# A change to a kernel

A Trainium2 kernel in raw Bass. Each change is traced through the code before it is run; then its result is given, and at the end why.

## The inputs

The reference program's inputs, by name, type and shape:

~~~text
x: float32 [8, 256, 128]
ctx_1024: float32 [8, 256, 128]
mask_BxS_ik0: int32 [8, 256]
mask_Bx1x1xS2_ff0: float32 [8, 1, 1, 256]
L0_ffn_W1: float32 [512, 128]
L0_ffn_b1: float32 [512]
L0_ffn_W2: float32 [128, 512]
L0_ffn_b2: float32 [128]
L1_xattn_Wq: float32 [128, 1024]
L1_xattn_Wkv: float32 [128, 2048]
L1_xattn_Wout: float32 [1024, 128]
L1_xattn_bout: float32 [128]
L1_ffn_bn_gamma: float32 [128]
L1_ffn_bn_beta: float32 [128]
L1_ffn_w_q: float32 [2048, 128]
L1_ffn_keys_p: float32 [8, 32, 2, 128]
L1_ffn_down: float32 [8192, 128]
L1_ffn_up: float32 [8192, 128]
L2_xattn_Wq: float32 [128, 128]
L2_xattn_bq: float32 [128]
L2_xattn_Wk: float32 [128, 128]
L2_xattn_bk: float32 [128]
L2_xattn_Wv: float32 [128, 128]
L2_xattn_bv: float32 [128]
L2_xattn_Wo: float32 [128, 128]
L2_xattn_bo: float32 [128]
L2_ffn_w_red: float32 [128, 16]
L2_ffn_wg: float32 [8, 16]
L2_ffn_W1: float32 [8, 128, 256]
L2_ffn_b1: float32 [8, 256]
L2_ffn_W2: float32 [8, 256, 128]
L2_ffn_b2: float32 [8, 128]
L3_xattn_Wq: float32 [128, 1024]
L3_xattn_Wk: float32 [128, 1024]
L3_xattn_Wv: float32 [128, 1024]
L3_xattn_Wo: float32 [1024, 128]
L3_ffn_gate_w: float32 [8, 128]
L3_ffn_we_gate: float32 [8, 128, 128]
L3_ffn_we_up: float32 [8, 128, 128]
L3_ffn_we_down: float32 [8, 128, 128]
L3_ffn_ws_gate: float32 [256, 128]
L3_ffn_ws_up: float32 [256, 128]
L3_ffn_ws_down: float32 [128, 256]
~~~

## The kernel

This version passes the check below. Parts that the changes do not touch are left out, as marked.

~~~python
from contextlib import ExitStack
import concourse.bass as bass
from concourse import mybir
from concourse.alu_op_type import AluOpType as ALU
ACT = mybir.ActivationFunctionType
AX = mybir.AxisListType.X
F32 = mybir.dt.float32
BF16 = mybir.dt.bfloat16
I32 = mybir.dt.int32
U32 = mybir.dt.uint32
P = 128
D = 128
BATCH, SEQ = 8, 256
TOKENS = BATCH * SEQ
TILES = TOKENS // P
TPB = SEQ // P
# ... lines 17 to 21 left out
GROUPS = TOKENS // GROUP
# ... lines 23 to 30 left out
LAYERS = ["raw", "ffn0", "rows", "ffn1", "bias", "ffn2", "keys", "ffn3"]
# ... lines 32 to 39 left out
        self.after = dict(base, ctx=base["ctx"] + BATCH, xn=base["xn"] + TPB * BATCH, ln=base["ln"] + BATCH,
                          stat=base["stat"] + 7 * BATCH, stages=base["stages"] + 1)
# ... lines 42 to 45 left out
        self.after = dict(base, ctx=base["ctx"] + (BATCH if kind == "raw" else 0), xn=base["xn"] + TPB * BATCH, ln=base["ln"] + BATCH,
                          stat=base["stat"] + 7 * BATCH, stages=base["stages"] + 1)
# ... lines 48 to 53 left out
def build(nc, w, out, layers):
    with ExitStack() as ctx:
        def sb(name, shape, dt=F32):
            return ctx.enter_context(nc.sbuf_tensor("sb_" + name, shape, dt))
        def sem(name):
            return ctx.enter_context(nc.semaphore(name))
        x = sb("x", [P, TILES, D])
        xn_all = sb("xn_all", [P, TILES, D])
        xnT_all = sb("xnT_all", [P, TOKENS])
        ident = sb("ident", [P, P])
        identB = sb("identB", [P, P], BF16)
        triB = sb("triB", [P, 2, P], BF16)
        onesB = sb("onesB", [P, P], BF16)
# ... lines 67 to 84 left out
        both = sb("both", [P, 4096])
# ... lines 86 to 96 left out
        halves = xnT_all[:].rearrange("p (a n) -> p a n", a=2)
# ... lines 98 to 123 left out
        psum = ctx.enter_context(nc.psum_tensor("bank", [P, 8 * GROUP], F32))
        bank = [psum[:, i * GROUP:(i + 1) * GROUP] for i in range(8)]
# ... lines 126 to 180 left out
        S = dict(
            x=x, xn_all=xn_all, xnT_all=xnT_all, ident=ident, identB=identB, bank=bank, psum=psum, outT=outT, QT=QT, OT=OT,
            both=both, KM=KM, VP=VP, stats=stats, mv=mv, veps=veps, vbits=vbits, rstd=rstd,
            onesB=onesB, w_in=w_in, const_in=const_in, stat_step=stat_step,
# ... lines 185 to 189 left out
        for kind in kinds[:layers]:
# ... lines 191 to 194 left out
            else:
                plan.append(Narrow(kind, now, ("raw", "bias").index(kind)))
# ... lines 197 to 204 left out
        S["routed_x"] = nc.dram_tensor("routed_x", [ROWS, D], F32).ap()
        S["routed_out"] = nc.dram_tensor("routed_out", [SLOTS * P, D], F32).ap()
# ... lines 207 to 211 left out
        weights = {"rows": (WQ1, WK1, WV1, WO1), "keys": (WQ3, WK3, WV3, WO3), "bias": (WQ2, WK2, WV2, WO2)}
        @block.sync
        def _(sp):
            sp.dma_start(x[:, 0:TPB, :], w["x"][:, 0:TPB, :]).then_inc(x_in, 16)
            sp.dma_start(ctxT_in[:], ctxT_v[:, 0:SEQ]).then_inc(ctx_in, 16)
            for dst, name in ((headmask, "headmask"), (ident, "ident"), (identB, "identB"), (triB, "triB")):
# ... lines 218 to 222 left out
            layer_weights = (
                ("rows", ((WQ1, "WQ1"), (WK1, "WK1"), (WV1, "WV1"), (WO1, "WO1"), (bo1, "bo1"))),
                ("ffn1", ()),
                ("bias", ((WQ2, "WQ2"), (WK2, "WK2"), (WV2, "WV2"), (WO2, "WO2"), (bq2, "bq2"),
# ... lines 227 to 231 left out
            for A in layers_attn:
                more = A is not layers_attn[-1]
                if A.kind == "keys":
                    sp.wait_ge(ffn.lnT_done, 3 * GROUPS)
                    sp.dma_start(keymask, w["keymask"].broadcast_to([P, TOKENS])).then_inc(keymask_in, 16)
                if A.kind == "bias":
# ... lines 238 to 243 left out
                with sp.Fori(0, BATCH - 1) as b:
                    sp.wait_ge(ctx_ready, A.ctx + b + 1)
                    sp.dma_start(ctxT_in[:], ctxT_v[:, bass.ts(b + 1, SEQ)]).then_inc(ctx_in, 16)
# ... lines 247 to 252 left out
                if A is layers_attn[0]:
                    for kind, pairs in layer_weights:
                        if kind.startswith("ffn"):
                            ffn.loads(sp, kind)
                        for dst, name in pairs:
                            src = w["bq2" if name == "bq2row" else name]
                            if name in ("bo1", "bo2", "bq2row"):
                                src = src.rearrange("p o -> o p").broadcast_to([P, D])
# ... lines 261 to 279 left out
        def own_queries(m, i):
            flat = XA[:, m % 2, i].rearrange("p s d -> p (s d)")
            return bass.AP(tensor=flat.tensor, offset=flat.offset, ap=[list(flat.ap[0]), [32, 4], [D + 8, 4], [1, 8]])
# ... lines 283 to 289 left out
        def narrow_tensor(pe, A, following):
            WQ, WK, WV, WO = weights.get(A.kind, (None,) * 4)
            biased_kind = A.kind == "bias"
# ... lines 293 to 305 left out
            def ahead_of_all():
                pe.wait_ge(w_in[layer_of[A.kind]], 16 * 9)
                pe.wait_ge(ctx_all_in, 16)
                for n, home in enumerate(AHEAD):
                    pe.matmul(bank[home][:], WK[:], ctx_all[:, n * GROUP:(n + 1) * GROUP],
                              start=True, stop=True).then_inc(pre_done, 1)
                for n, home in enumerate(AHEAD):
                    pe.wait_ge(pre_out, n + 1)
                    for t in range(TPG):
                        last = pe.matmul(bank[home][:, t * P:(t + 1) * P],
# ... lines 316 to 331 left out
            def scores(n, k):
# ... lines 333 to 351 left out
                for r in range(4):
                    if k < 2:
                        diag, tri = bank[r][:].rearrange("p (s n) -> p s n", s=2)[:, :, P:2 * P], triB[:]
                    else:
                        diag, tri = bank[r][:], triB[:, 0:1, :].broadcast_to([P, 4, P])
                    last = pe.matmul(diag, identB[:], tri, start=False, stop=True)
# ... lines 358 to 370 left out
            def turned_scores(b, k):
                at = turned_home(b, k)
                if k == 0:
# ... lines 374 to 380 left out
                    for r in range(4):
                        pe.matmul(bank[4 + r][:], triB[:, 0, :], identB[:].unsqueeze(1).broadcast_to([P, 4, P]),
# ... lines 383 to 391 left out
                else:
# ... lines 393 to 407 left out
                    for r in range(4):
                        diag = bank[at + r][:].rearrange("p (s n) -> p s n", s=2)[:, :, P:2 * P]
                        last = pe.matmul(diag, triB[:, 0, :], identB[:].unsqueeze(1).broadcast_to([P, 2, P]),
# ... lines 411 to 442 left out
            def turn_heads(back, home):
                pe.wait_ge(n_fin, 2 * A.g(back) + 2)
                pe.wait_ge(n_copied, 3 * A.g(BATCH - 1) + 3)
                for i in range(TPB):
                    last = pe.transpose(home[:, SEQ + i * P:SEQ + (i + 1) * P], heads_all[:, TPB * back + i, :],
                                        ident[:])
                last.then_inc(n_ln, 1)
            def last_products(back, home):
                pe.wait_ge(n_xnT, A.g(BATCH) + 1 + back - (BATCH - 3))
                out_product(back, home)
# ... lines 453 to 503 left out
        def narrow_scalar(act, A, following):
            biased_kind = A.kind == "bias"
# ... lines 506 to 518 left out
            def ahead_of_all():
                act.wait_ge(w_in[layer_of[A.kind]], 16 * 9)
                for n, home in enumerate(AHEAD):
                    act.wait_ge(pre_done, n + 1)
                    act.activation(keys_all[:, n * GROUP:(n + 1) * GROUP], bank[home][:], ACT.Identity, bias=bk2[:])\
                       .then_inc(pre_out, 1)
                for n, home in enumerate(AHEAD):
                    act.wait_ge(pre_done, 4 + n + 1)
                    act.activation(values_all[:, TPG * n:TPG * n + TPG, :],
                                   bank[home][:].rearrange("p (t d) -> p t d", t=TPG), ACT.Copy).then_inc(pre_out, 1)
            def queries(m):
# ... lines 530 to 532 left out
                act.activation(QTN[:, m % 2, :], bank[3][:, 0:SEQ], ACT.Identity, bias=bq2[:]).then_inc(n_kq_out, 1)
# ... lines 534 to 557 left out
            def turned_heads(back, home):
                act.wait_ge(n_ln, A.lns(BATCH + back - (BATCH - 3)))
                act.wait_ge(n_out, back)
                act.activation(XO[:, SEQ:2 * SEQ], home[:, SEQ:2 * SEQ], ACT.Copy).then_inc(n_xnT, 1)
# ... lines 562 to 599 left out
        def narrow_vector(dve, A, following):
            biased_kind = A.kind == "bias"
# ... lines 602 to 640 left out
            def reduce_half(n, k, r, src):
# ... lines 642 to 649 left out
                to = bass.AP(tensor=flat.tensor, offset=flat.offset + first, ap=[list(flat.ap[0])] + dims)
                return dve.tensor_reduce(to, src, AX, ALU.max, negate=True)
            def finish(b, half_):
# ... lines 653 to 660 left out
                for s in range(2):
                    last = dve.tensor_tensor(own[:, 2 * half_ + s], src[:, s, :, :, 0:8],
                                             inv[:, s].unsqueeze(3).broadcast_to([P, TPB, 4, 8]), ALU.mult)
# ... lines 664 to 717 left out
            dve.nop().then_inc(stage_done, 1)
        def narrow_pool(pool, A):
            biased_kind = A.kind == "bias"
# ... lines 721 to 762 left out
            def bias_residual(m):
                pool.wait_ge(xn_ready, A.xn + TPB * m + TPB)
                xb = x[:, TPB * m:TPB * m + TPB, :]
                pool.tensor_tensor(xb, xb, bo2[:].unsqueeze(1).broadcast_to([P, TPB, D]), ALU.add).then_inc(n_biased, 1)
# ... lines 767 to 801 left out
        def wide_parts(eng, step):
            for u in range(STEPS):
                step("first", 0, u)
            with eng.Fori(1, BATCH - 1) as b:
# ... lines 806 to 813 left out
        def wide_tensor(pe, A, following):
# ... lines 815 to 902 left out
            def step(part, b, u):
                more, behind = part != "last", part != "first"
# ... lines 905 to 946 left out
        def wide_scalar(act, A, following):
# ... lines 948 to 955 left out
            def exps(b, t, tiles):
                g = pair(b, t)
                for i in tiles:
                    for h in range(2):
                        act.wait_ge(w_neg, 4 * g + 2 * i + h + 1)
                        p = PRW[:, t % 4, h, i, :]
                        last = act.activation(p, p, ACT.Exp, scale=-1.0, bias=wneg[:, t % 4, h, i:i + 1],
# ... lines 963 to 978 left out
            def step(part, b, u):
                more, behind = part != "last", part != "first"
# ... lines 981 to 1005 left out
        def wide_vector(dve, A, following):
            def pair(b, t):
                return A.pairs + PAIRS * b + t
            def penalty(b):
                if A.kind == "rows":
                    dve.tensor_copy(pen[:, 0:TPB], rowpen[:, bass.ds(TPB * b, TPB)]).then_inc(w_pen, 1)
                else:
                    dve.tensor_copy(pen[:], keymask[:, bass.ds(b * SEQ, SEQ)]).then_inc(w_pen, 1)
# ... lines 1014 to 1032 left out
            def add_out(b):
# ... lines 1034 to 1036 left out
                xb = x[:, bass.ds(TPB * b, TPB), :]
                dve.tensor_tensor(xb, bank[7][:, 0:SEQ].rearrange("p (i d) -> p i d", i=TPB), xb, ALU.add)\
                   .then_inc(w_added, 1)
            def maxima(b, t):
# ... lines 1041 to 1049 left out
                for i in range(TPB):
                    mask = pen[:, i:i + 1].broadcast_to([P, SEQ]) if A.kind == "rows" else pen[:]
# ... lines 1052 to 1065 left out
            def step(part, b, u):
                more, behind = part != "last", part != "first"
# ... lines 1068 to 1074 left out
                if A.kind == "keys" and part == "first":
# ... lines 1076 to 1131 left out
            dve.nop().then_inc(stage_done, 1)
        def wide_pool(pool, A):
            def step(part, b, u):
                for t in (2 * u, 2 * u + 1):
                    pool.wait_ge(w_inv, A.pairs + PAIRS * b + t + 1)
                    for i in range(TPB):
                        p = PRW[:, t % 4, :, i, :]
                        pool.tensor_tensor(p, p, winv[:, t % 4, :, i:i + 1].broadcast_to([P, 2, SEQ]),
                                           ALU.mult).then_inc(w_norm, 1)
                if A.kind == "keys" and part == "first":
                    for t in ROUTED_LATER[u + 1]:
                        ffn.gather_routed(pool, t)
                if u == 0 and part != "last":
                    rsqrt(pool, 0, TPB, A.ln + b + 1)
                if u == 1 and A.kind == "rows":
                    pool.wait_ge(xn_ready, A.xn + TPB * b + TPB)
                    xb = x[:, bass.ds(TPB * b, TPB), :]
                    pool.tensor_tensor(xb, xb, bo1[:].unsqueeze(1).broadcast_to([P, TPB, D]), ALU.add)\
# ... lines 1150 to 1154 left out
        def _(pe):
# ... lines 1156 to 1163 left out
        def _(act):
# ... lines 1165 to 1184 left out
        def masks(dve):
            dve.wait_ge(const_in, 16 * 4)
            dve.tensor_reduce(slabmask[:], headmask[:].rearrange("p (r s) -> p s r", s=4), AX, ALU.add)\
               .then_inc(n_masks, 1)
            dve.tensor_reduce(oneat[:], ident[:].rearrange("p (r c) -> p c r", c=32)[:, 0:32:16, :], AX, ALU.add)\
# ... lines 1190 to 1192 left out
        def start_vector(dve, A):
            if A.kind != "bias":
# ... lines 1195 to 1200 left out
        def _(dve):
# ... lines 1202 to 1209 left out
        def rsqrt(pool, lo, hi, ln, rounds=range(NEWTON)):
# ... lines 1211 to 1232 left out
        def _(pool):
# ... lines 1234 to 1246 left out
        self.after = dict(base, xn=base["xn"] + TILES, ln=base["ln"] + norms,
                          stat=base["stat"] + EARLY + 2 * TPB + 6 + (GROUPS + 4 if norms == 3 else 0),
                          stages=base["stages"] + 1)
# ... lines 1250 to 1255 left out
EXPERTS = 8
CAPACITY = 640
SLOTS = TILES + EXPERTS - 1
REGION = TOKENS
ROWS = (EXPERTS - 1) * REGION + SLOTS * P
CHUNK = 4
ROUTED_CHUNKS = (SLOTS + CHUNK - 1) // CHUNK
def feed_forward(nc, ctx, sb, sem, S, w):
    x, xn_all, xnT_all, ident, identB = (S[n] for n in ("x", "xn_all", "xnT_all", "ident", "identB"))
    bank, outT, QT, OT, both, KM, VP = (S[n] for n in ("bank", "outT", "QT", "OT", "both", "KM", "VP"))
    stats, mv, veps, vbits, rstd = (S[n] for n in ("stats", "mv", "veps", "vbits", "rstd"))
    onesB, w_in, const_in, psum = S["onesB"], S["w_in"], S["const_in"], S["psum"]
# ... lines 1268 to 1290 left out
    f1b = sb("f1b", [P, 16])
# ... lines 1292 to 1297 left out
    iota8 = sb("iota8", [P, EXPERTS])
    before = sb("before", [P, P], BF16)
    gt = {n: sb("g_" + n, [P, TILES, EXPERTS]) for n in ("lg", "m8", "e8", "idxf", "oh1", "oh2", "comb", "t1", "pre", "r")}
    idx8 = sb("idx8", [P, TILES, EXPERTS], U32)
    gs = {n: sb("gs_" + n, [P, TILES]) for n in ("z", "zi", "p1", "p2", "den", "di", "w1", "w2")}
    picks = sb("picks", [P, TILES, EXPERTS], BF16)
    routed_x, routed_out, W1ALL = S["routed_x"], S["routed_out"], S["W1ALL"]
    zrow = sb("zrow", [P, D])
    homes, homes_f = sb("homes", [P, TILES], U32), sb("homes_f", [P, TILES])
    places, place_f, first_best = sb("places", [P, TILES], U32), sb("place_f", [P, TILES]), sb("first_best", [P, TILES])
    slot_expert, slot_row = sb("slot_expert", [P, SLOTS], U32), sb("slot_row", [P, SLOTS], U32)
    XS = W1ALL[:, 0:SLOTS * P].rearrange("p (s d) -> p s d", s=SLOTS)
    OG = W1ALL[:, 0:TOKENS].rearrange("p (t d) -> p t d", t=TILES)
# ... lines 1311 to 1316 stand in the diff
    slots_f, steps_f = small[:, 0:24], small[:, 24:40]
    upto = small[:, 40:104].rearrange("p (a b) -> p a b", a=EXPERTS)
    reach = small[:, 104:232].rearrange("p (e k) -> p e k", e=EXPERTS)
    n_tiles, ends, spare = small[:, 232:240], small[:, 240:248], small[:, 248:256]
# ... lines 1321 to 1326 stand in the diff
    absjunk = above
    act_ring = both[:, 0:2048].rearrange("p (r n) -> p r n", r=4)
    gated_ring = both[:, 2048:4096].rearrange("p (r n) -> p r n", r=4)
    shared_u = VP[:].rearrange("p a b c -> p (a b c)")[:, 0:2048].rearrange("p (r n) -> p r n", r=4)
    shared_out = OT[:].rearrange("p (g a) b -> p g (a b)", g=GROUPS)
    abs_ready, abs_sum, scale_ready = sem("abs_ready"), sem("abs_sum"), sem("scale_ready")
    tern_step = sem("tern_step")
    lnT_done, xnT_ready = sem("lnT_done"), sem("xnT_ready")
    up_done = {i: sem(f"up_done{i}") for i in (0, 1, 3)}
# ... lines 1336 to 1343 left out
    top_done, combos_done, best_done = sem("top_done"), sem("combos_done"), sem("best_done")
    sum_ready = sem("sum_ready")
    sig_ready = sem("sig_ready")
    gated_ready = sem("gated_ready")
    wT_done = sem("wT_done")
    mixed = sem("mixed")
    gate_w_step = sem("gate_w_step")
    lg_done = sem("lg_done")
    gate_step = sem("gate_step")
# ... lines 1353 to 1366 stand in the diff
    sh_down, sh_out, sh_added = sem("sh_down"), sem("sh_out"), sem("sh_added")
    class Programs:
        pass
    F = Programs()
    F.lnT_done, F.added, F.WKQ, F.sums = lnT_done, added, WKQ, mixed
    lists = {
        "ffn0": ((W1T, "W1T"), (W2T, "W2T"), (b1c, "b1c"), (b2c, "b2c")),
        "ffn1": ((WKQ, "WKQ"), (keysT, "keysT"), (downT, "downT"), (up, "up"), (gamma, "gamma"), (beta, "beta")),
        "ffn2": ((F2, "F2"), (f1b, "f1b"), (wredT, "wredT"), (wg, "wg"), (iota8, "iota8")),
# ... lines 1376 to 1382 left out
    def weights_in(eng, A):
        eng.wait_ge(w_in[layer_no[A.kind]], 16 * len(lists[A.kind]))
# ... lines 1385 to 1415 left out
    def turn_group(pe, A, g):
        pe.wait_ge(xn_ready, A.xn + TPG * (g + 1))
        home = norm_home(A, g)
        for i in range(TPG):
            last = pe.transpose(home[:, i * P:(i + 1) * P], xn_all[:, TPG * g + i, :], ident[:])
        last.then_inc(lnT_done, 1)
    def copy_group(act, A, g):
        act.wait_ge(lnT_done, GROUPS * A.index + g + 1)
        act.activation(xnT_all[:, g * GROUP:(g + 1) * GROUP], norm_home(A, g)[:], ACT.Copy).then_inc(xnT_ready, 1)
# ... lines 1425 to 1434 left out
    def back_tensor(pe, A, g, home):
        pe.wait_ge(outT_ready[A.index], g + 1)
        pe.wait_ge(added[A.index], g + 1)
        for i in range(TPG):
            last = pe.transpose(home[:, i * P:(i + 1) * P], outT[:, i * P:(i + 1) * P], ident[:])
        last.then_inc(back_done[A.index], 1)
    def add_vector(dve, A, g, home):
# ... lines 1442 to 1444 left out
        xg = x[:, bass.ds(TPG * g, TPG), :]
        dve.tensor_tensor(xg, home[:].rearrange("p (i d) -> p i d", i=TPG), xg, ALU.add).then_inc(added[A.index], 1)
    def known_zero(g):
        return isinstance(g, int) and g == 0
    def groups(eng, body):
        body(0)
        with eng.Fori(1, GROUPS) as g:
            body(g)
    def with_adds(dve, A, home, body, before_last):
        dve.nop().then_inc(added[A.index], 1)
        groups(dve, body)
        before_last()
        add_vector(dve, A, GROUPS - 1, home)
# ... lines 1458 to 1466 left out
    def tensor0(pe, A):
        pe.wait_ge(tern_step, 4)
        pe.wait_ge(xnT_ready, GROUPS - 1)
        for s in range(3):
            pe.matmul(bank[s][:], W1T[:, s * P:(s + 1) * P], xnT_all[:, 0:GROUP],
                      start=True, stop=True).then_inc(up_done[0], 1)
        norm_tensor(pe, A)
        def body(g):
            if known_zero(g):
                pe.wait_ge(xnT_ready, GROUPS * A.index + GROUPS)
            for s in range(4):
# ... lines 1478 to 1481 left out
                pe.matmul(bank[s][:], W1T[:, s * P:(s + 1) * P], xnT_all[:, bass.ts(g, GROUP)],
# ... lines 1483 to 1495 left out
    def scalar0(act, A):
        weights_in(act, A)
        norm_scalar(act, A)
        def body(g):
            for s in range(4):
# ... lines 1501 to 1503 left out
                act.activation(hidden[:, s, :], bank[s][:], ACT.Gelu, bias=b1c[:, s:s + 1]).then_inc(act_ready[0], 1)
# ... lines 1505 to 1507 left out
            act.activation(outT[:], bank[4][:], ACT.Identity, bias=b2c[:]).then_inc(outT_ready[0], 1)
# ... lines 1509 to 1535 left out
    def steps1(eng, step):
# ... lines 1537 to 1539 left out
        with eng.Fori(1, GROUPS - 1) as g:
# ... lines 1541 to 1554 left out
    def tensor1(pe, A):
# ... lines 1556 to 1562 left out
        def lower(i, half_):
            for c in range(4):
                last = pe.matmul(bank[6 + half_][:, c * P:(c + 1) * P],
                                 downT[:, (4 * half_ + c) * P:(4 * half_ + c + 1) * P],
                                 xnT_all[:, bass.ds(i * P, P)], start=True, stop=True)
# ... lines 1568 to 1613 left out
    def tables_ahead(act, A):
# ... lines 1615 to 1617 left out
        src, kind = {"ffn0": (b2c[:], ACT.Gelu), "ffn1": (gamma[:], ACT.Gelu), "ffn2": (f1b[:, 0:1], ACT.Gelu),
                     "ffn3": (SG[:, 0, 0:1], ACT.Silu)}[A.kind]
        act.activation(scratch[:, 5:6], src, kind)
    def scalar1(act, A):
# ... lines 1622 to 1624 left out
        def inputs(first, i, t):
            if first > 1:
                act.wait_ge(sim_done, i - 1)
            act.activation(xbT[:, t % 2, :], xnT_all[:, bass.ds(i * P, P)], ACT.Identity, bias=bn_c[:], scale=bn_a[:])\
# ... lines 1629 to 1665 left out
    def pool1(pool, A):
        def step(first, last_, i, t):
# ... lines 1668 to 1671 left out
            for h in range(PK_HEADS):
# ... lines 1673 to 1677 left out
                pool.tensor_tensor(dst, s[:, h, 0, :].unsqueeze(2).broadcast_to([P, NK, NK]),
                                   s[:, h, 1, :].unsqueeze(1).broadcast_to([P, NK, NK]), ALU.add)\
                    .then_inc(sum_ready, 1)
        steps1(pool, step)
    def vector1(dve, A, before_last):
        norm_vector(dve, A)
        for g in range(GROUPS):
            dve.wait_ge(xnT_ready, GROUPS * A.index + g + 1)
            dve.bn_stats(bnstats[:, g, :], xnT_all[:, g * GROUP:(g + 1) * GROUP]).then_inc(stat_step, 1)
# ... lines 1687 to 1706 left out
        def combine(i, t):
            dve.wait_ge(top_done, 16 * i + 16)
            pair = top[:, t % 2].rearrange("p (h q) k -> p h q k", q=2)
            for lo, hi, n, at in BANDS:
                dst = combos[:, :, at:at + (hi - lo) * n].rearrange("p h (a b) -> p h a b", b=n)
                dve.tensor_tensor(dst, pair[:, :, 0, lo:hi].unsqueeze(3).broadcast_to([P, PK_HEADS, hi - lo, n]),
                                  pair[:, :, 1, 0:n].unsqueeze(2).broadcast_to([P, PK_HEADS, hi - lo, n]), ALU.add)\
# ... lines 1714 to 1727 left out
        def add_tile(i):
            dve.wait_ge(back_done[1], i + 1)
            xi = x[:, bass.ds(i, 1), :].rearrange("p a d -> p (a d)")
# ... lines 1731 to 1762 left out
    def up3(pe, g, n):
# ... lines 1764 to 1767 left out
        pe.matmul(bank[2 * (n % 2)][:], WG[:, n, :], xnT_all[:, bass.ts(g, GROUP)], start=True, stop=True)
        pe.matmul(bank[2 * (n % 2) + 1][:], WU[:, n, :], xnT_all[:, bass.ts(g, GROUP)],
                  start=True, stop=True).then_inc(up_done[3], 1)
    def shared_up(pe, q):
# ... lines 1772 to 1774 left out
        pe.matmul(bank[2 * u][:], SG[:, u, :], xnT_all[:, g * GROUP:(g + 1) * GROUP], start=True, stop=True)
        pe.matmul(bank[2 * u + 1][:], SU[:, u, :], xnT_all[:, g * GROUP:(g + 1) * GROUP],
# ... lines 1777 to 1807 left out
            pool.tensor_tensor(xg, xg, shared_out[:, g, :].rearrange("p (i d) -> p i d", i=TPG), ALU.add)\
                .then_inc(sh_added, 1)
        for q in range(2 * GROUPS):
            product(q)
            if q >= 5 and q % 2 == 1:
                add((q - 5) // 2)
        add(GROUPS - 2)
        add(GROUPS - 1)
    def gate_logits(pe, A, groups_):
        k = A.index - 2
# ... lines 1818 to 1824 stand in the diff
                    last.then_inc(r_lg, 1)
            elif g == GROUPS - 1:
                last.then_inc(lg_done, 1)
    def gate_counts(pe):
        pe.wait_ge(count_done, 1)
        flat = picks[:].rearrange("p t e -> p (t e)")
        width = TILES * EXPERTS
        pe.matmul(bank[7][:, 0:width], before[:], flat, start=True, stop=True)
        for n in range(1, TILES):
            last = pe.matmul(bank[7][:, n * EXPERTS:width], onesB[:], flat[:, 0:width - n * EXPERTS],
# ... lines 1835 to 1839 left out
    def gate_vector(dve, A):
        n = [0]
        def link(ins):
            n[0] += 1
            ins.then_inc(gate_step, 1)
            dve.wait_ge(gate_step, n[0])
        def wide(a):
            return a.unsqueeze(2).broadcast_to([P, TILES, EXPERTS])
        lg, m8, e8, oh1, oh2, comb, t1 = (gt[q] for q in ("lg", "m8", "e8", "oh1", "oh2", "comb", "t1"))
        dve.wait_ge(lg_done, 1)
        link(dve.tensor_copy(lg[:].rearrange("p t e -> p (t e)"), bank[6][:, 0:TILES * EXPERTS]))
        for i in range(TILES):
            ins = dve.max(m8[:, i, :], lg[:, i, :])
# ... lines 1853 to 1855 left out
        for i in range(TILES):
            ins = dve.max_index(idx8[:, i, :], m8[:, i, :], lg[:, i, :])
# ... lines 1858 to 1862 left out
        iota = iota8[:].unsqueeze(1).broadcast_to([P, TILES, EXPERTS])
        link(dve.tensor_tensor(oh1[:], wide(gt["idxf"][:, :, 0]), iota, ALU.is_equal))
        link(dve.tensor_tensor(oh2[:], wide(gt["idxf"][:, :, 1]), iota, ALU.is_equal))
        dve.tensor_tensor(picks[:], oh1[:], oh2[:], ALU.add).then_inc(count_done, 1)
        dve.wait_ge(gexp_done, 1)
        link(dve.tensor_reduce(gs["z"][:], e8[:], AX, ALU.add))
# ... lines 1869 to 1894 left out
    def prepare_squares(dve):
# ... lines 1896 to 1898 left out
        dve.tensor_reduce(wnorm[:, 0:1], wsq[:], AX, ALU.add).then_inc(gate_w_step, 1)
    def prepare_vector(dve):
        dve.wait_ge(gate_w_step, 3)
        dve.tensor_scalar(wnorm[:, 2:3], wnorm[:, 1:2], 1e-4, None, ALU.max).then_inc(gate_w_step, 1)
        dve.wait_ge(gate_w_step, 4)
        dve.reciprocal(wnorm[:, 3:4], wnorm[:, 2:3]).then_inc(gate_w_step, 1)
        dve.wait_ge(gate_w_step, 5)
        dve.tensor_scalar(wgn[:], wg[:], wnorm[:, 3:4], None, ALU.mult).then_inc(gate_w_step, 2)
    def prepare_turned_vector(dve):
        dve.wait_ge(gate_w_step, 8)
        dve.tensor_copy(wgnT[:], bank[0][0:16, 0:8]).then_inc(gate_w_step, 1)
# ... lines 1910 to 1915 stand in the diff
        sp.wait_ge(setup_done, 3)
        n = ROWS // P
        whole = routed_x.rearrange("(p n) d -> p n d", n=n)
        for lo in range(0, n, 27):
# ... lines 1920 to 1940 stand in the diff
                sp.wait_ge(r_out, s + 1)
                sp.dma_start(routed_out[lo * P:(s + 1) * P, :].rearrange("(s p) d -> p s d", p=P), OS[:, lo:s + 1, :])\
                  .then_inc(r_stored, 16)
    def count_part(pe, part):
        lo, hi = PARTS[part]
        flat = picks[:].rearrange("p t e -> p (t e)")
        pe.wait_ge(r_pick, part + 1)
        first, end = lo * EXPERTS, hi * EXPERTS + (EXPERTS if hi == TILES else 0)
        last = pe.matmul(bank[7][:, first:hi * EXPERTS], before[:], flat[:, first:hi * EXPERTS], start=True, stop=True)
        for n in range(1, end // EXPERTS):
            at = max(first, n * EXPERTS)
            last = pe.matmul(bank[7][:, at:end], onesB[:], flat[:, at - n * EXPERTS:end - n * EXPERTS],
                             start=False, stop=True, skip_group_check=True)
        if hi == TILES:
            last = pe.matmul(bank[7][:, hi * EXPERTS:end], onesB[:], flat[:, 0:EXPERTS],
                             start=False, stop=True, skip_group_check=True)
# ... lines 1957 to 1963 stand in the diff
            last = pe.transpose(bank[4 + c % 2][:, (s - lo) * P:(s - lo + 1) * P], XS[:, s, :], ident[:])
        last.then_inc(rows_turned, 1)
    def tensor2(pe, A):
        weights_in(pe, A)
        gate_logits(pe, A, range(GROUPS - 1))
        count_part(pe, 0)
        norm_tensor(pe, A)
        gate_logits(pe, A, (GROUPS - 1,))
        count_part(pe, 1)
        def up(s):
            if s % CHUNK == 0:
                pe.wait_ge(rowsT_ready, s // CHUNK + 1)
            if s >= 3:
# ... lines 1977 to 1987 stand in the diff
            for h in range(2):
                last = pe.matmul(bank[DOWN_HOMES[s % 3]][:, 0:D], HID[:, s % 8, h, :],
# ... lines 1990 to 1996 stand in the diff
            if s < SLOTS:
                up(s)
            if s >= 2:
                down(s - 2)
            if s % CHUNK == CHUNK - 1 and s // CHUNK + 2 < ROUTED_CHUNKS:
                turn_rows(pe, s // CHUNK + 2)
# ... lines 2003 to 2027 stand in the diff
        dve.wait_ge(r_lg, part + 1)
        link(dve.tensor_reduce(top1, lg, AX, ALU.max))
        link(dve.tensor_tensor(eq, lg, wide(top1), ALU.is_equal))
        link(dve.scalar_tensor_tensor(out=val, in0=eq, scalar=-float(EXPERTS), in1=iota, op0=ALU.mult, op1=ALU.add))
        link(dve.tensor_reduce(low, val, AX, ALU.min))
        dve.tensor_tensor(picks[:, lo:hi, :], val, wide(low), ALU.is_equal).then_inc(r_pick, 1)
        link(dve.tensor_tensor(gt["t1"][:, lo:hi, :], lg, wide(top1), ALU.subtract))
        link(dve.tensor_scalar(low, low, float(EXPERTS), float(REGION), ALU.add, ALU.mult))
    def place_part(dve, part, link):
        lo, hi = PARTS[part]
        dve.wait_ge(r_count, part + 1)
        link(dve.tensor_tensor(gt["pre"][:, lo:hi, :],
                               bank[7][:, lo * EXPERTS:hi * EXPERTS].rearrange("p (t e) -> p t e", e=EXPERTS),
                               picks[:, lo:hi, :], ALU.mult))
        link(dve.tensor_reduce(place_f[:, lo:hi], gt["pre"][:, lo:hi, :], AX, ALU.add))
        dve.tensor_tensor(places[:, lo:hi], place_f[:, lo:hi], first_best[:, lo:hi], ALU.add).then_inc(r_place, 1)
    def slot_tables(dve, link):
        for k in range(3):
            link(dve.tensor_scalar(slots_f[:, 8 * k:8 * k + 8], iota8[:], float(8 * k), None, ALU.add))
        for k in range(2):
            link(dve.tensor_scalar(steps_f[:, 8 * k:8 * k + 8], iota8[:], float(P), float(8 * P * k), ALU.mult, ALU.add))
        square = [P, EXPERTS, EXPERTS]
        link(dve.tensor_tensor(upto, iota8[:].unsqueeze(2).broadcast_to(square),
                               iota8[:].unsqueeze(1).broadcast_to(square), ALU.is_ge))
        total = bank[7][:, TILES * EXPERTS:(TILES + 1) * EXPERTS]
        link(dve.tensor_tensor(reach, total.unsqueeze(2).broadcast_to([P, EXPERTS, 16]),
                               steps_f.unsqueeze(1).broadcast_to([P, EXPERTS, 16]), ALU.is_gt))
        link(dve.tensor_reduce(n_tiles, reach, AX, ALU.add))
        link(dve.tensor_tensor(cums, upto, n_tiles.unsqueeze(1).broadcast_to(square), ALU.mult))
        link(dve.tensor_reduce(ends, cums, AX, ALU.add))
        table = [P, SLOTS, 7]
        link(dve.tensor_tensor(past, slots_f[:, 0:SLOTS].unsqueeze(2).broadcast_to(table),
                               ends[:, 0:7].unsqueeze(1).broadcast_to(table), ALU.is_ge))
        link(dve.tensor_scalar(spare, n_tiles, -1.0, float(REGION // P), ALU.mult, ALU.add))
        link(dve.tensor_reduce(expert_f, past, AX, ALU.add))
        link(dve.tensor_copy(slot_expert[:], expert_f))
        link(dve.tensor_tensor(moved, past, spare[:, 0:7].unsqueeze(1).broadcast_to(table), ALU.mult))
# ... lines 2065 to 2084 stand in the diff
            pool.wait_ge(r_place, part + 1)
# ... lines 2086 to 2091 stand in the diff
    def vector2(dve, A, before_last):
        weights_in(dve, A)
        n = [0]
        def link(ins):
# ... lines 2096 to 2109 stand in the diff
        link(dve.tensor_reduce(gs["z"][:], gt["e8"][:], AX, ALU.add))
        link(dve.reciprocal(gs["zi"][:], gs["z"][:]))
        def copy_rows(c):
# ... lines 2113 to 2123 stand in the diff
            if s % CHUNK == 1 and s // CHUNK + 2 < ROUTED_CHUNKS:
                copy_rows(s // CHUNK + 2)
        for t in range(TPB):
            add_routed(dve, t)
        dve.wait_ge(added[2], TPB)
        before_last()
    def tensor3(pe, A):
        weights_in(pe, A)
        gate_logits(pe, A, range(GROUPS - 1))
        norm_tensor(pe, A)
# ... lines 2134 to 2189 left out
    def vector3(dve, A, before_last):
# ... lines 2191 to 2208 left out
        def combine(g, n):
# ... lines 2210 to 2219 left out
            if n == EXPERTS - 1:
                dve.wait_ge(comb_step, TPG * (before + 1))
                dve.nop().then_inc(added[3], 1)
        dve.nop().then_inc(added[3], 1)
# ... lines 2224 to 2227 left out
    def setup_vector(dve):
        dve.memset(onesB[:], 1.0).then_inc(setup_done, 1)
# ... lines 2230 to 2237 left out
    def vector(dve, A, before_last):
        {"ffn0": vector0, "ffn1": vector1, "ffn2": vector2, "ffn3": vector3}[A.kind](dve, A, before_last)
        dve.wait_ge(added[A.index], {"ffn1": TILES, "ffn2": TPB}.get(A.kind, GROUPS + 1))
        dve.nop().then_inc(stage_done, 1)
# ... lines 2242 to 2276 left out
def lay_out(np, ml_dtypes, **i):
# ... lines 2278 to 2290 left out
    a = dict(
# ... lines 2292 to 2296 left out
        ident=np.eye(P, dtype=np.float32), identB=np.eye(P, dtype=np.float32).astype(bf),
# ... lines 2298 to 2309 left out
        bv2=c(np.broadcast_to(i["L2_xattn_bv"], (P, D))),
        F1=c(i["L2_ffn_W1"].transpose(1, 0, 2)), f1b=c(i["L2_ffn_b1"].reshape(16, P).T),
        F2=c(i["L2_ffn_W2"].reshape(16, P, D).transpose(1, 0, 2)), b2pad=b2pad,
        wredT=c(i["L2_ffn_w_red"].T), wg=c(i["L2_ffn_wg"]),
        sel=sel.astype(bf), iota8=c(np.broadcast_to(np.arange(8, dtype=np.float32), (P, 8))),
        before=(np.arange(P)[:, None] < np.arange(P)[None, :]).astype(bf),
# ... lines 2316 to 2323 left out
~~~

## The check

Each version is built for the chip and then run in the instruction-level simulator with its race detector on. The run must end, and the outputs must be finite and agree with the reference within bounds. A version can fail by a data race, a semaphore race, a deadlock, NaN or inf, wrong values, a read of memory that it has not written, or a refusal by the build. The simulator fills memory that was never written with NaN and refuses most reads of bytes that still belong to an earlier tile. The race detector takes semaphore waits and drains, with what follows from them, as order. Queue order serves between TensorE's matmuls and transposes, except in the row-tile case below; on another engine it does not order a compute instruction's write after an earlier compute instruction's read, whatever the distance. It also counts as data races, when nothing orders them, two engines on one PSUM bank and 32-partition quadrant, reads included; two matmuls from different row tiles of one tiling mode into one bank and quadrant; and two Pool instructions in which different Q7 cores both read or both write the same 16 partitions, the cores being counted from each operand's start partition. A wait on an engine's compute instruction covers its earlier compute instructions. Most reads of SBUF or PSUM bytes last written under another tensor's name are refused, padding included.

## Change 1, to the kernel above

~~~diff
--- before.py
+++ after.py
@@ -1311,6 +1311,8 @@
     XST = KM[:].rearrange("p a b c -> p (a b c)")[:, 0:SLOTS * P]
     W1R = [VP[:].rearrange("p a b c -> p (a b c)")[:, 256 * n:256 * n + 256] for n in range(8)]
     W1R += [OT[:].rearrange("p a b -> p (a b)")[:, 256 * n:256 * n + 256] for n in range(8)]
+    more_W1 = sb("more_W1", [P, SLOTS - 16, 256])
+    W1R += [more_W1[:, n, :] for n in range(SLOTS - 16)]
     HID = VP[:].rearrange("p a b c -> p (a b c)")[:, 2048:4096].rearrange("p (s h n) -> p s h n", s=8, h=2)
     OS = both[:, 0:SLOTS * P].rearrange("p (s d) -> p s d", s=SLOTS)
     small = QT[:].rearrange("p a b -> p (a b)")
@@ -1321,6 +1323,9 @@
     cums = small[:, 256:320].rearrange("p (a b) -> p a b", a=EXPERTS)
     past = small[:, 512:512 + SLOTS * 7].rearrange("p (s e) -> p s e", e=7)
     moved = small[:, 768:768 + SLOTS * 7].rearrange("p (s e) -> p s e", e=7)
+    is_expert = small[:, 1024:1024 + SLOTS * EXPERTS].rearrange("p (s e) -> p s e", e=EXPERTS)
+    biases = small[:, 1280:1280 + SLOTS * 2 * EXPERTS].rearrange("p (s h e) -> p s h e", h=2, e=EXPERTS)
+    slot_bias = small[:, 1664:1664 + SLOTS * 2].rearrange("p (s h) -> p s h", h=2)
     rows_f, expert_f = small[:, 320:320 + SLOTS], small[:, 352:352 + SLOTS]
     B2R = sb("B2R", [P, EXPERTS, D])
     above, below = (B2R[:].rearrange("p e d -> p (e d)")[:, 512 * k:512 * k + 512] for k in range(2))
@@ -1353,14 +1358,16 @@
     gexp_go, gexp_done = sem("gexp_go"), sem("gexp_done")
     count_done = sem("count_done")
     cleared = sem("cleared")
-    r_lg, r_best, r_pick, r_count = sem("r_lg"), sem("r_best"), sem("r_pick"), sem("r_count")
+    r_lg, r_pick, r_count = sem("r_lg"), sem("r_pick"), sem("r_count")
     r_step, r_place, r_scattered = sem("r_step"), sem("r_place"), sem("r_scattered")
     r_table, r_gate = sem("r_table"), sem("r_gate")
-    rows_in = [sem(f"rows_in{c}") for c in range(ROUTED_CHUNKS // 2)]
+    rows_in = [sem(f"rows_in{c}") for c in range(ROUTED_CHUNKS)]
+    w1_in = sem("w1_in")
     rows_turned, rowsT_ready = sem("rows_turned"), sem("rowsT_ready")
     r_up, r_hid, r_down, r_out = sem("r_up"), sem("r_hid"), sem("r_down"), sem("r_out")
     r_stored = sem("r_stored")
-    back_in = [sem(f"back_in{b}") for b in range(BATCH)]
+    BACK = (0, 0, 1, 1, 2, 2, 2, 2, 3, 3, 3, 3, 4, 4, 4, 4)
+    back_in = [sem(f"back_in{b}") for b in range(5)]
     prod_step, comb_step = sem("prod_step"), sem("comb_step")
     down_done = [None, sem("down_done3")]
     sh_up, sh_act, sh_prod = sem("sh_up"), sem("sh_act"), sem("sh_prod")
@@ -1818,7 +1825,8 @@
         for g in groups_:
             pe.wait_ge(xnT_ready, GROUPS * A.index + g + 1)
             for i in range(TPG * g, TPG * g + TPG):
-                last = pe.matmul(bank[6][:, i * EXPERTS:(i + 1) * EXPERTS], xnT_all[:, i * P:(i + 1) * P],
+                home = bank[1 if k == 0 and g == GROUPS - 1 else 6]
+                last = pe.matmul(home[:, i * EXPERTS:(i + 1) * EXPERTS], xnT_all[:, i * P:(i + 1) * P],
                                  gateW[:, k, :], start=True, stop=True)
             if A.index == 2:
                 if g >= GROUPS - 2:
@@ -1910,6 +1918,7 @@
     def prepare_gate_vector(dve):
         dve.wait_ge(gate_w_step, 10)
         dve.tensor_copy(gateW[:, 0, :], bank[4][:, 0:8]).then_inc(gate_w_step, 1)
+    WAITING = 50
     UP_HOMES, DOWN_HOMES = (0, 1, 6), (2, 3, 7)
     PARTS = ((0, TILES - TPG), (TILES - TPG, TILES))
     def clear_routed(sp):
@@ -1920,21 +1929,20 @@
             sp.dma_start(whole[:, lo:lo + 27, :], zrow[:].unsqueeze(1).broadcast_to([P, 27, D])).then_inc(cleared, 16)
         sp.dma_start(B2R[:].rearrange("p e d -> p (e d)"), w["b2pad"][0:EXPERTS, :].rearrange(
             "(o e) d -> o (e d)", o=1).broadcast_to([P, EXPERTS * D])).then_inc(cleared, 16)
+    def first_weights(eng, s):
+        e = eng.value_load(slot_expert[0:1, s:s + 1], min_val=0, max_val=EXPERTS - 1)
+        eng.dma_start(W1R[s], w["F1"][:, bass.ds(e, 1), :].rearrange("p a n -> p (a n)")).then_inc(w1_in, 16)
+    def load_rows(eng, s):
+        row = eng.value_load(slot_row[0:1, s:s + 1], min_val=0, max_val=ROWS // P - 1)
+        eng.dma_start(XS[:, s, :], routed_x[bass.ds(row * P, P), :]).then_inc(rows_in[s // CHUNK], 16)
     def routed_sync(sp):
-        sp.wait_ge(r_table, 1)
-        def first_weights(s):
-            e = sp.value_load(slot_expert[0:1, s:s + 1], min_val=0, max_val=EXPERTS - 1)
-            sp.dma_start(W1R[s % 16], w["F1"][:, bass.ds(e, 1), :].rearrange("p a n -> p (a n)"))\
-              .then_inc(rows_in[s // (2 * CHUNK)], 16)
-        for s in range(16):
-            first_weights(s)
+        sp.wait_ge(r_table, 2)
+        for s in range(0, SLOTS, 2):
+            first_weights(sp, s)
         sp.wait_ge(r_scattered, 16 * TILES)
         for s in range(SLOTS):
-            row = sp.value_load(slot_row[0:1, s:s + 1], min_val=0, max_val=ROWS // P - 1)
-            sp.dma_start(XS[:, s, :], routed_x[bass.ds(row * P, P), :]).then_inc(rows_in[s // (2 * CHUNK)], 16)
-        for s in range(16, SLOTS):
-            sp.wait_ge(r_up, s - 15)
-            first_weights(s)
+            if s // CHUNK % 2 == 0:
+                load_rows(sp, s)
         for s in range(SLOTS):
             if s % CHUNK == CHUNK - 1 or s == SLOTS - 1:
                 lo = s - s % CHUNK
@@ -1957,7 +1965,7 @@
         last.then_inc(r_count, 1)
     def turn_rows(pe, c):
         lo, hi = CHUNK * c, min(CHUNK * c + CHUNK, SLOTS)
-        pe.wait_ge(rows_in[c // 2], 32 * (min(CHUNK * (c // 2 * 2 + 2), SLOTS) - CHUNK * (c // 2 * 2)))
+        pe.wait_ge(rows_in[c], 16 * (hi - lo))
         if c >= 2:
             pe.wait_ge(rowsT_ready, c - 1)
         for s in range(lo, hi):
@@ -1977,11 +1985,11 @@
                 pe.wait_ge(r_hid, s - 2)
             for h in range(2):
                 last = pe.matmul(bank[UP_HOMES[s % 3]][:, h * P:(h + 1) * P],
-                                 W1R[s % 16][:, h * P:(h + 1) * P],
+                                 W1R[s][:, h * P:(h + 1) * P],
                                  XST[:, s * P:(s + 1) * P], start=True, stop=True)
             last.then_inc(r_up, 1)
         def down(s):
-            e = pe.value_load(slot_expert[0:1, s:s + 1], min_val=0, max_val=EXPERTS - 1)
+            e = experts[s]
             pe.wait_ge(r_hid, s + 1)
             if s >= 3:
                 pe.wait_ge(r_out, s - 2)
@@ -1990,7 +1998,11 @@
                                  F2[:, bass.ds(e * 2 + h, 1), :].rearrange("p a n -> p (a n)"),
                                  start=h == 0, stop=h == 1)
             last.then_inc(r_down, 1)
-        pe.wait_ge(r_table, 1)
+        for _ in range(WAITING):
+            pe.matmul(bank[0][:], identB[:], onesB[:].unsqueeze(1).broadcast_to([P, 4, P]), start=True, stop=True)
+        pe.wait_ge(r_table, 2)
+        experts = [pe.value_load(slot_expert[0:1, s:s + 1], min_val=0, max_val=EXPERTS - 1) for s in range(SLOTS)]
+        pe.wait_ge(w1_in, 16 * SLOTS)
         turn_rows(pe, 0)
         turn_rows(pe, 1)
         for s in range(SLOTS + 2):
@@ -2003,25 +2015,27 @@
     def scalar2(act, A):
         weights_in(act, A)
         norm_scalar(act, A)
-        act.wait_ge(r_best, 1)
+        act.wait_ge(r_table, 1)
         act.activation(gt["e8"][:], gt["t1"][:], ACT.Exp).then_inc(r_gate, 1)
         act.activation(scratch[:, 5:6], f1b[:, 0:1], ACT.Gelu)
-        act.wait_ge(r_table, 1)
+        act.wait_ge(r_table, 2)
+        for s in range(1, SLOTS, 2):
+            first_weights(act, s)
+        act.wait_ge(r_table, 3)
         for s in range(SLOTS):
-            e = act.value_load(slot_expert[0:1, s:s + 1], min_val=0, max_val=EXPERTS - 1)
             act.wait_ge(r_up, s + 1)
             if s >= 8:
                 act.wait_ge(r_down, s - 7)
             for h in range(2):
                 last = act.activation(HID[:, s % 8, h, :], bank[UP_HOMES[s % 3]][:, h * P:(h + 1) * P], ACT.Gelu,
-                                      bias=f1b[:, bass.ds(e * 2 + h, 1)])
+                                      bias=slot_bias[:, s, h:h + 1])
             last.then_inc(r_hid, 1)
     def gate_part(dve, part, link):
         lo, hi = PARTS[part]
         n = hi - lo
         def wide(a):
             return a.unsqueeze(2).broadcast_to([P, n, EXPERTS])
-        lg = bank[6][:, lo * EXPERTS:hi * EXPERTS].rearrange("p (t e) -> p t e", e=EXPERTS)
+        lg = bank[6 if part == 0 else 1][:, lo * EXPERTS:hi * EXPERTS].rearrange("p (t e) -> p t e", e=EXPERTS)
         eq, val = gt["oh1"][:, lo:hi, :], gt["r"][:, lo:hi, :]
         top1, low = gs["z"][:, lo:hi], first_best[:, lo:hi]
         iota = iota8[:].unsqueeze(1).broadcast_to([P, n, EXPERTS])
@@ -2065,20 +2079,28 @@
         link(dve.tensor_reduce(rows_f, moved, AX, ALU.add))
         link(dve.tensor_tensor(slot_row[:], rows_f, slots_f[:, 0:SLOTS], ALU.add))
         dve.nop().then_inc(r_table, 1)
+        link(dve.tensor_tensor(is_expert, expert_f.unsqueeze(2).broadcast_to([P, SLOTS, EXPERTS]),
+                               iota8[:].unsqueeze(1).broadcast_to([P, SLOTS, EXPERTS]), ALU.is_equal))
+        own_bias = f1b[:].rearrange("p (e h) -> p h e", h=2)
+        for h in range(2):
+            link(dve.tensor_tensor(biases[:, :, h, :], is_expert,
+                                   own_bias[:, h, :].unsqueeze(1).broadcast_to([P, SLOTS, EXPERTS]), ALU.mult))
+        link(dve.tensor_reduce(slot_bias, biases, AX, ALU.add))
+        dve.nop().then_inc(r_table, 1)
         link(dve.tensor_tensor(ends, ends, n_tiles, ALU.subtract))
         link(dve.tensor_scalar(ends, ends, float(P), None, ALU.mult))
         link(dve.tensor_tensor(gt["pre"][:], picks[:], ends.unsqueeze(1).broadcast_to([P, TILES, EXPERTS]), ALU.mult))
         link(dve.tensor_reduce(homes_f[:], gt["pre"][:], AX, ALU.add))
         link(dve.tensor_tensor(homes[:], homes_f[:], place_f[:], ALU.add))
     def add_routed(dve, t):
-        dve.wait_ge(back_in[t // TPB], 16 * TPB)
+        dve.wait_ge(back_in[BACK[t]], 16 * BACK.count(BACK[t]))
         dve.scalar_tensor_tensor(out=x[:, t, :], in0=OG[:, t, :], scalar=gs["zi"][:, t:t + 1], in1=x[:, t, :],
                                  op0=ALU.mult, op1=ALU.add).then_inc(added[2], 1)
     def wait_routed(dve, n):
         dve.wait_ge(added[2], n)
     def gather_routed(pool, t):
         pool.indirect_dma_start(OG[:, t, :], None, routed_out, bass.IndirectOffsetOnAxis(ap=homes[:, t:t + 1], axis=0))\
-            .then_inc(back_in[t // TPB], 16)
+            .then_inc(back_in[BACK[t]], 16)
     def pool2(pool, A):
         pool.wait_ge(cleared, 16 * 6)
         for part, (lo, hi) in enumerate(PARTS):
@@ -2086,6 +2108,11 @@
             for t in range(lo, hi):
                 pool.indirect_dma_start(routed_x, bass.IndirectOffsetOnAxis(ap=places[:, t:t + 1], axis=0),
                                         xn_all[:, t, :], None).then_inc(r_scattered, 16)
+        pool.wait_ge(r_table, 2)
+        pool.wait_ge(r_scattered, 16 * TILES)
+        for s in range(SLOTS):
+            if s // CHUNK % 2 == 1:
+                load_rows(pool, s)
         pool.wait_ge(r_stored, 16 * ROUTED_CHUNKS)
         for t in range(2 * TPB):
             gather_routed(pool, t)
@@ -2096,14 +2123,14 @@
             n[0] += 1
             ins.then_inc(r_step, 1)
             dve.wait_ge(r_step, n[0])
-        gate_part(dve, 0, link)
         tile_stats(dve, EARLY, TILES, A.stat + EARLY + 3)
-        place_part(dve, 0, link)
         S["root"](dve, EARLY, TILES, A.ln + 1)
         dve.wait_ge(newton_step, LN_CHAIN * (A.ln + 2))
         normalise(dve, EARLY, TILES)
+        gate_part(dve, 0, link)
+        place_part(dve, 0, link)
         gate_part(dve, 1, link)
-        dve.nop().then_inc(r_best, 1)
+        dve.nop().then_inc(r_table, 1)
         place_part(dve, 1, link)
         slot_tables(dve, link)
         dve.wait_ge(r_gate, 1)
@@ -2113,11 +2140,12 @@
             lo, hi = CHUNK * c, min(CHUNK * c + CHUNK, SLOTS)
             dve.wait_ge(rows_turned, c + 1)
             dve.tensor_copy(XST[:, lo * P:hi * P], bank[4 + c % 2][:, 0:(hi - lo) * P]).then_inc(rowsT_ready, 1)
+        experts = [dve.value_load(slot_expert[0:1, s:s + 1], min_val=0, max_val=EXPERTS - 1) for s in range(SLOTS)]
         copy_rows(0)
         copy_rows(1)
         dve.wait_ge(cleared, 16 * 6)
         for s in range(SLOTS):
-            e = dve.value_load(slot_expert[0:1, s:s + 1], min_val=0, max_val=EXPERTS - 1)
+            e = experts[s]
             dve.wait_ge(r_down, s + 1)
             dve.tensor_tensor(OS[:, s, :], bank[DOWN_HOMES[s % 3]][:, 0:D],
                               B2R[:, bass.ds(e, 1), :].rearrange("p a n -> p (a n)"), ALU.add).then_inc(r_out, 1)
~~~

### Trace

1. The hunks in order.
- Buffers: `more_W1` [P, 7, 256] is added, so `W1R` has 23 entries. `is_expert`, `biases` and `slot_bias` are new views in `small` (QT).
- Semaphores: `r_best` goes. `rows_in` grows from 3 to 6, `w1_in` is new, `back_in` shrinks from 8 to 5 with the map `BACK`.
- `gate_logits`: group 3 of ffn2 goes to bank 1.
- `WAITING` = 50.
- `first_weights` and `load_rows` are split between queues: SP and ACT for weights, SP and Pool for rows.
- `turn_rows` waits per chunk.
- `up` reads `W1R[s]`, and PE value loads are hoisted. 50 filler matmuls go to bank 0.
- `scalar2` waits on `r_table` 1, 2, 3 and takes its bias from `slot_bias`.
- `gate_part` reads bank 1 for part 1.
- `slot_tables` adds the bias table.
- `pool2` loads odd chunks.
- `vector2` runs the normalisation before `gate_part(0)`. DVE value loads are hoisted.

2. Sizes. SLOTS = 16 + 7 = 23 and ROUTED_CHUNKS = 6. `more_W1` takes 7 × 256 × 4 = 7168 bytes per partition; the total cannot be formed from the printed lines. In `small`, `moved` ends at 929, `is_expert` spans 1024 to 1208, `biases` 1280 to 1648 and `slot_bias` 1664 to 1710. None overlaps `rows_f` (320 to 343) or `expert_f` (352 to 375). QT's declaration is left out, so its bound of at least 1710 elements is not shown. Semaphores: 8 + 3 + 1 = 12 removed, 5 + 6 + 1 = 12 present. The count against the 256 of the Trainium skill's overview is unchanged.

3. Does moving `gate_part(0)` behind `normalise` make a cycle? PE does `gate_logits` for groups 0 to 2 (`r_lg` = 1), then `count_part(0)` waits `r_pick` 1. DVE first runs `tile_stats`, `root`, `dve.wait_ge(newton_step, ...)` and `normalise`, then waits `r_lg` 1. The root is handed `dve`, and `pool2` as printed holds no rsqrt, so no PE product of this stage appears in that wait. DVE then gives `r_pick` 1, PE gives `r_count` 1, and `place_part(0)` goes on. PE's `norm_tensor` finds `xn_ready` done, ACT copies, group 3 logits give `r_lg` 2, picks give `r_pick` 2, and counts give `r_count` 2. No cycle.

4. Did the removed early waits (`r_lg` 1, `r_count` 1) guard the normalisation's writes into `xn_all`? The last tiles' x values depend on the previous layer's final output products, and PE issues those after its transposes of `xn_all`. Since DVE needs those x values, the order survives. The exact lines of the previous layer's tail are left out. Pool's scatter of part 0 reads tiles 0 to 11, while the normalisation is now entirely before `r_place` 1.

5. Bank 6: DVE posts `r_pick` 1 and still reads `lg` for `t1`. Now xn is ready already, so PE can reach group 3's logits during that read. With bank 6 as home this would collide, since the Trainium skill's PSUM page counts any two engines on one bank and quadrant. The new `home = bank[1 ...]` takes it to bank 1, columns 96 to 127. DVE reads `bank[... 1][:, 96:128]` in part 1 after `r_lg` 2. Indices agree, and part 0 stays in 6.

6. Bank 7: `place_part(0)` reads it after `r_count` 1. `count_part(1)` writes it only after `r_pick` 2, which DVE issues behind the linked read. Closed. `norm_home` for ffn2 is left out; if it were 6 or 7, the transposes could meet DVE's reads. Nothing printed says so.

7. Filler matmuls: bank 0, identB [P, 128] against onesB broadcast [P, 4, 128], 512 columns of bf16 into fp32, within one bank. Who else may be reading bank 0? PE has waited `xnT_ready` 12 (ACT's earlier work) and `r_pick` 2 (DVE's earlier work). DVE's remaining `t1` read is in bank 1 and its counts read in bank 7. `up(0)` overwrites with `start=True` on the same engine. `up(1)` writes bank 1 after `r_table` 2, behind the linked `t1`. `up(2)` writes bank 6, likewise.

8. `r_table`: DVE alone increments it, to 1 after `gate_part(1)`, 2 after `slot_row`, 3 after `slot_bias`, each nop behind a link wait. ACT's Exp waits 1, with both parts of `t1` written. DVE waits `r_gate` after posting 3, and ACT gives `r_gate` before waiting 2. No cycle.

9. Weights: SP loads s = 0, 2, …, 22 (12), ACT loads 1, 3, …, 21 (11); total 23 × 16 = 368 = `16 * SLOTS`. Two queues share `w1_in`, but the only wait is for the full total, so no partial fill can meet it. The DMA page's warning on shared semaphores concerns smaller thresholds. Are earlier readers of VP and OT past? ACT waits `r_table` 2, which hangs on `r_count` 2 from PE, the same chain as SP's. `W1R[0..7]` is VP 0 to 2047 and HID is 2048 to 4095. No slot is reused, so the vanished `r_up` wait guarded nothing that remains.

10. Rows: chunks 0, 2, 4 by SP (4, 4, 4 slots), 1, 3, 5 by Pool (4, 4, 3). `turn_rows(5)` waits 16 × 3 = 48 and the others 64, each from one queue. Both queues wait `r_scattered` 256 before reading `routed_x`, and Pool waits `r_table` 2 before its value loads of `slot_row`. Gathers overwrite the same bytes (OG) only after `r_stored` 96, which implies all transposes.

11. Bias: the old index was `e * 2 + h`. `own_bias` reads f1b as "(e h) -> h e", one-hot times that, summed over e, giving f1b[2e + h]. `expert_f` is an integer count 0 to 7, so `is_equal` is exact. `slot_bias[:, s, h:h+1]` is [P, 1] fp32 in SBUF, legal for ACTIVATE. f1b is loaded, since DVE runs `weights_in`. ACT waits `r_table` 3 before its first read.

12. `back_in`: `pool2` gathers t = 0 to 3, which fill groups 0 and 1 with 32 each; `add_routed(0)` waits 32. Groups 2, 3, 4 need 64, four gathers each, from `ROUTED_LATER`, whose lists are left out. A list splitting 4 to 7 across steps could stall DVE; the printed lines do not show that.

13. Hoisted value loads: 23 live values on PE and on DVE. PE's come after `r_table` 2 and DVE's after linked writes of `slot_expert`. The Trainium skill does not give a register limit. The values are used as before, in `e * 2 + h` and in B2R.

14. Weighing: no certain fault was met. Remaining risks are unseen lines: the space total, QT's size, registers, `ROUTED_LATER`, `norm_home`. The riskiest new access is group 3's logits while DVE still reads part 0's; `home = bank[1 if k == 0 and g == GROUPS - 1 else 6]` closes it. The forecast is that the version passes.

Verdict before the run: it passes the check (chance of passing: 78 in 100).

### Result

The version passed the check.

## Why change 1 passed

A near version failed with a data race:

~~~text
PsumBankConflict: PSUM bank conflict (core 0): PE WRITE(bank) and the earlier DVE READ(bank) both use PSUM bank 6, partitions 0-31, and nothing orders them: the earlier instruction is DVE instruction #2240 and engine PE is only synchronized with DVE instructions through #2239.
Prior Instruction I-12530 : DVE TensorTensor out=[dt.float32@sb_g_t1_set:[[128, 128], [1, 96]]] in=[dt.float32@bank_set+3072:[[4096, 128], [1, 96]], dt.float32@sb_gs_z_set:[[16, 128], [1, 12], [0, 8]]] op=AluOpType.subtract  update:S[r_step]++1
[cut]
~~~

From that version to this one:

~~~diff
--- before.py
+++ after.py
@@ -1826,5 +1826,6 @@
             pe.wait_ge(xnT_ready, GROUPS * A.index + g + 1)
             for i in range(TPG * g, TPG * g + TPG):
-                last = pe.matmul(bank[6][:, i * EXPERTS:(i + 1) * EXPERTS], xnT_all[:, i * P:(i + 1) * P],
+                home = bank[1 if k == 0 and g == GROUPS - 1 else 6]
+                last = pe.matmul(home[:, i * EXPERTS:(i + 1) * EXPERTS], xnT_all[:, i * P:(i + 1) * P],
                                  gateW[:, k, :], start=True, stop=True)
             if A.index == 2:
@@ -1940,6 +1941,7 @@
             first_weights(sp, s)
         sp.wait_ge(r_scattered, 16 * TILES)
-        for s in range(0, SLOTS, 2):
-            load_rows(sp, s)
+        for s in range(SLOTS):
+            if s // CHUNK % 2 == 0:
+                load_rows(sp, s)
         for s in range(SLOTS):
             if s % CHUNK == CHUNK - 1 or s == SLOTS - 1:
@@ -2034,5 +2036,5 @@
         def wide(a):
             return a.unsqueeze(2).broadcast_to([P, n, EXPERTS])
-        lg = bank[6][:, lo * EXPERTS:hi * EXPERTS].rearrange("p (t e) -> p t e", e=EXPERTS)
+        lg = bank[6 if part == 0 else 1][:, lo * EXPERTS:hi * EXPERTS].rearrange("p (t e) -> p t e", e=EXPERTS)
         eq, val = gt["oh1"][:, lo:hi, :], gt["r"][:, lo:hi, :]
         top1, low = gs["z"][:, lo:hi], first_best[:, lo:hi]
@@ -2109,6 +2111,7 @@
         pool.wait_ge(r_table, 2)
         pool.wait_ge(r_scattered, 16 * TILES)
-        for s in range(1, SLOTS, 2):
-            load_rows(pool, s)
+        for s in range(SLOTS):
+            if s // CHUNK % 2 == 1:
+                load_rows(pool, s)
         pool.wait_ge(r_stored, 16 * ROUTED_CHUNKS)
         for t in range(2 * TPB):
~~~

The weakest place is bank 6 while DVE still reads the logits of tiles 0 to 11. `gate_part` lets PE go with `.then_inc(r_pick, 1)` and only afterwards issues the `t1` subtract, which reads `lg` again. The passing kernel ran `gate_part(0)` before `normalise`. Group 3's logits wait for `xnT_ready`, which follows that normalisation, so the linked subtract was finished by then. Change 1 puts `normalise` first, and PE's waits for group 3 no longer cover the subtract.

The near version kept `bank[6]` for every group. Its message names DVE #2240, a subtract into `sb_g_t1` of 96 columns from `bank_set+3072`, which is 6 × 512. PE was synchronized only through #2239, likely the `picks` instruction that carries `r_pick`. The message does not print the PE instruction; likely it is a group 3 logits matmul.

Here `home = bank[1 if k == 0 and g == GROUPS - 1 else 6]` sends those matmuls to bank 1, and `bank[6 if part == 0 else 1]` makes part 1 read there. The next printed PE writes to banks 1 and 6, `up(1)` and `up(2)`, follow `r_table` 2, behind the linked subtracts.

The deciding rule, two engines on one bank and 32-partition quadrant unordered, is in the check and the message. The PSUM page of the Trainium skill describes the same collision as measured on trn2. The simulator pass settles nothing about a chip.

The trace in hindsight. The forecast was right. Step 5 decided it: it found the early `r_pick`, the later `t1` read and the bank 1 line, and the near version's message bears that out. Step 4's account of the previous layer's tail rested on left-out lines. Steps 2, 6, 12 and 13 left open the space total, QT's size, `norm_home`, `ROUTED_LATER` and the hoisted value loads; the pass settles these for the build and the simulator only.

To carry over. When a stage is moved ahead of PSUM reads that its waits used to cover, check each read issued after the releasing increment against the other engine's next write to that bank, and check that a new home is changed for writer and reader alike.
